# A change to a kernel

A Trainium2 kernel in raw Bass. Each change is traced through the code before it is run; then its result is given, and at the end why.

## The inputs

The reference program's inputs, by name, type and shape:

~~~text
L0_attn_x: float32 [2, 2048, 256]
L0_attn_ln1_w: float32 [256]
L0_attn_ln1_b: float32 [256]
L0_attn_ln2_w: float32 [256]
L0_attn_ln2_b: float32 [256]
L0_attn_in_proj_w: float32 [1024, 256]
L0_attn_conv_w: float32 [512, 1, 4]
L0_attn_conv_b: float32 [512]
L0_attn_x_proj_w: float32 [160, 512]
L0_attn_dt_proj_w: float32 [512, 128]
L0_attn_dt_proj_b: float32 [512]
L0_attn_A_log: float32 [512, 16]
L0_attn_D_skip: float32 [512]
L0_attn_out_proj_w: float32 [256, 512]
L0_attn_ff_proj_w: float32 [1024, 256]
L0_attn_ff_out_w: float32 [256, 512]
L0_ffn_router_w: float32 [256, 8]
L0_ffn_Wa: float32 [8, 256, 128]
L0_ffn_Wb: float32 [8, 128, 256]
~~~

## The kernel

This version passes the check below. Parts that the changes do not touch are left out, as marked.

~~~python
import math
from contextlib import ExitStack
import concourse.bass as bass
from concourse import mybir
B, L, DM, DI, S, TAPS, DTR, HID = 2, 2048, 256, 512, 16, 4, 128, 1024
NE, RANK = 8, 128
P = 128
T = 256
SUB = T // P
KM = DM // P
NJ = DI // P
NC = L // T
G = 4
NG = S // G
RINGG = 2
RA = 4
RC = 4
RX = 2
HALVES = 2
PAIR = NJ // HALVES
FILLS = S * HALVES
BANKS_BX = 3
F1 = HID // 2 // P
EPS = 1e-5
NORM_FLOOR = 1e-12
LIFT = 20
ONE_PASS_SUM = True
C_CONVW, C_CONVB, C_DTB, C_DSKIP, C_ALOG = 0, NJ * TAPS, NJ * TAPS + NJ, NJ * TAPS + 2 * NJ, NJ * TAPS + 3 * NJ
C_LN1W = C_ALOG + NJ * S
C_LN1B, C_LN2W, C_LN2B = C_LN1W + KM, C_LN1W + 2 * KM, C_LN1W + 3 * KM
NPAR = C_LN1W + 4 * KM
IN_UNITS = ["uT", "x0", "x1"]
DT_UNITS = ["low", "dt0", "dt1", "BT", "z0", "z1", "UT0", "UT1"]
BACK_UNITS = ["YG0", "YG1", "op", "vT", "G0", "G1", "A0", "A1", "fo", "xeT"]
TAIL_UNITS = ["rt", "cT", "wa0", "wa1", "wa2", "wa3", "wb"]
LINKS_IN = 1
LINKS_BACK = 2
LINKS_TAIL = 10
def count(per_step, step, k):
    c, b = step
    value = c * (2 * per_step) + (per_step * b + k)
    return max(value, 0) if isinstance(value, int) else value
def is_first(step):
    return isinstance(step[0], int) and step == (0, 0)
def is_last(step):
    return isinstance(step[0], int) and step == (NC - 1, B - 1)
def prev(step):
    c, b = step
    return (c, 0) if b else (c - 1, 1)
def bx_bank(fill):
    return fill % BANKS_BX
def bx_before(fill):
    return fill - BANKS_BX if fill >= BANKS_BX else (30, 31, 29)[fill] - FILLS
def h_slot(s):
    return s % 3 if s < S - 1 else 1
def h_before(s):
    if s == S - 1:
        return S - 3
    return s - 3 if s >= 3 else (12, 15, 14)[s] - S
def drive(eng, enter, ready, main, back, tail):
    def iteration(t, k, n, r, e):
        for s in range(S):
            if n:
                main(s, n, 0)
            if t:
                tail(s, t)
            if k:
                back(s, k)
            if r:
                ready(s, r)
            if e:
                enter(s, e)
            if n:
                main(s, n, 1)
    iteration(None, None, None, None, (0, 0))
    iteration(None, None, None, (0, 0), (0, 1))
    iteration(None, None, (0, 0), (0, 1), (1, 0))
    iteration(None, (0, 0), (0, 1), (1, 0), (1, 1))
    iteration((0, 0), (0, 1), (1, 0), (1, 1), (2, 0))
    iteration((0, 1), (1, 0), (1, 1), (2, 0), (2, 1))
    with eng.Fori(2, NC - 1) as c:
        iteration((c - 1, 0), (c - 1, 1), (c, 0), (c, 1), (c + 1, 0))
        iteration((c - 1, 1), (c, 0), (c, 1), (c + 1, 0), (c + 1, 1))
    iteration((NC - 2, 0), (NC - 2, 1), (NC - 1, 0), (NC - 1, 1), None)
    iteration((NC - 2, 1), (NC - 1, 0), (NC - 1, 1), None, None)
    iteration((NC - 1, 0), (NC - 1, 1), None, None, None)
    iteration((NC - 1, 1), None, None, None, None)
def mamba_moe(nc, x, params, w_in, w_x, w_dt, w_out, w_ff, w_fo, w_a, w_b, w_r, bc_scratch, cw_scratch, out):
    f32 = mybir.dt.float32
    ALU = mybir.AluOpType
    ACT = mybir.ActivationFunctionType
    X = mybir.AxisListType.X
# ... lines 93 to 95 left out
    with ctx:
        def sb(name, shape):
            return ctx.enter_context(nc.sbuf_tensor(name, shape, f32))
        def sem(name):
            return ctx.enter_context(nc.semaphore(name))
# ... lines 101 to 139 left out
        BT = sb("BT", [P, B, SUB, S])
        uTs = sb("uTs", [P, B, SUB, DI])
        sz = sb("sz", [P, B, SUB, DI])
        bxT = sb("bxT", [P, RX, SUB, DI])
        bC = sb("bC", [P, RINGG, G, T])
        dA = sb("dA", [P, RA, NJ, T])
        h = sb("h", [P, 3, NJ, T])
        hC = sb("hC", [P, RC, NJ, T])
        state = sb("state", [P, B, NJ, S])
        xb = sb("xb", [P, SUB, DM])
# ... lines 150 to 166 left out
        rden = sb("rden", [P, SUB])
        cw = sb("cw", [P, SUB, NE])
        cT = sb("cT", [NE, T])
        cbc = sb("cbc", [P, NE, T])
        u = sp_l
        hg = yg
        def pairs(half):
            return nx[:, half, 0:SUB * NE * NE].rearrange("p (j e f) -> p j e f", j=SUB, e=NE)
        gt, eq = pairs(0), pairs(1)
        psx = [ctx.enter_context(nc.psum_tensor(f"psx{i}", [P, PAIR, T], f32)) for i in range(BANKS_BX)]
        psy = [ctx.enter_context(nc.psum_tensor(f"psy{i}", [P, DI], f32)) for i in range(SUB)]
        psf = ctx.enter_context(nc.psum_tensor("psf", [P, 2, T], f32))
        psb = ctx.enter_context(nc.psum_tensor("psb", [P, 2, T], f32))
        pst = ctx.enter_context(nc.psum_tensor("pst", [P, 2, T], f32))
        loaded = {k: sem(f"loaded_{k}") for k in ("par", "in", "x", "dt", "out", "ff", "fo", "a", "b", "r")}
        ident_zero, ident_ready, skip_ready = sem("ident_zero"), sem("ident_ready"), sem("skip_ready")
        earlier_one, earlier_ready = sem("earlier_one"), sem("earlier_ready")
        consts_ready, state_zero, halo_zero = sem("consts_ready"), sem("state_zero"), sem("halo_zero")
        a_exp, a_ready, ln_one_ready = sem("a_exp"), sem("a_ready"), sem("ln_one_ready")
        filled_in, filled_dt, filled_back, filled_tail = (sem("filled_in"), sem("filled_dt"), sem("filled_back"),
                                                          sem("filled_tail"))
        xf_loaded, xb_loaded, xk_copied = sem("xf_loaded"), sem("xb_loaded"), sem("xk_copied")
        stats = [sem(f"stats{k}") for k in range(3)]
        lnv_done = [sem(f"lnv_done{k}") for k in range(4)]
        rstd_done = [sem(f"rstd_done{k}") for k in range(4)]
        var2_done = sem("var2_done")
        xn_done, un_done, uT_done = sem("xn_done"), sem("un_done"), sem("uT_done")
        halo_set, halo_kept, xm_done = sem("halo_set"), sem("halo_kept"), sem("xm_done")
        tap0_done, conv_tap, xc_done = sem("tap0_done"), sem("conv_tap"), sem("xc_done")
        low_done, bc_done, bc_stored = sem("low_done"), sem("bc_done"), sem("bc_stored")
        c_loaded = [sem(f"c_loaded{i}") for i in range(RINGG)]
        relu_done, sp_exp, sp_ln = sem("relu_done"), sem("sp_exp"), sem("sp_ln")
        sp_fix, sp_rest, dt_done, u_done = sem("sp_fix"), sem("sp_rest"), sem("dt_done"), sem("u_done")
        BT_done, uTs_done, z_copied, sz_done = sem("BT_done"), sem("uTs_done"), sem("z_copied"), sem("sz_done")
        bxT_done, bx_filled = sem("bxT_done"), sem("bx_filled")
        exp_done, scan_done, state_saved = sem("exp_done"), sem("scan_done"), sem("state_saved")
        hc_done, skip_added, y_summed = sem("hc_done"), sem("skip_added"), sem("y_summed")
        yg_done, yg_moved = sem("yg_done"), sem("yg_moved")
        x1_done, x1x_done, vn_done, vT_done = sem("x1_done"), sem("x1x_done"), sem("vn_done"), sem("vT_done")
        gate_done, hg_done = sem("gate_done"), sem("hg_done")
        x2_done, xe_done, eT_done = sem("x2_done"), sem("xe_done"), sem("eT_done")
        nrm_done, lnn_done, rn_done = sem("nrm_done"), sem("lnn_done"), sem("rn_done")
        lg_done, lgm_done, pr_done = sem("lg_done"), sem("lgm_done"), sem("pr_done")
        cw_done, cT_done, cw_stored, cbc_loaded = sem("cw_done"), sem("cT_done"), sem("cw_stored"), sem("cbc_loaded")
        hE_done, fin_done, out_stored = sem("hE_done"), sem("fin_done"), sem("out_stored")
        in_chain, back_chain, tail_chain = sem("in_chain"), sem("back_chain"), sem("tail_chain")
        def pcol(col):
            return par[:, col:col + 1]
        def in_fill(name, m):
            return count(len(IN_UNITS), m, IN_UNITS.index(name) + 1)
        def dt_fill(name, m):
            return count(len(DT_UNITS), m, DT_UNITS.index(name) + 1)
        def back_fill(name, m):
            return count(len(BACK_UNITS), m, BACK_UNITS.index(name) + 1)
        def tail_fill(name, m):
            return count(len(TAIL_UNITS), m, TAIL_UNITS.index(name) + 1)
        block = ctx.enter_context(nc.Block())
        @block.sync
        def _(sp):
            def flat(w):
                return w[:, :, :].rearrange("p k m -> p (k m)") if len(w.shape) == 3 else w[:, :]
            def value(v):
                if not isinstance(v, int):
                    sp.compute_val(v)
                return v
            def load_x(m):
                copied = value(count(1, m, 0))
                sp.wait_ge(xn_done, copied)
                sp.dma_start(xf[:, :, :], x_v[m[0], m[1]]).then_inc(xf_loaded, 16)
            sp.dma_start(par[:, :], params).then_inc(loaded["par"], 16)
            load_x((0, 0))
            for key, dst, src in (("in", w_in_sb, w_in), ("x", w_x_sb, w_x), ("dt", w_dt_sb, w_dt)):
                sp.dma_start(flat(dst), src).then_inc(loaded[key], 16)
            late = [("out", w_out_sb, w_out), ("ff", w_ff_sb, w_ff), ("fo", w_fo_sb, w_fo), ("r", w_r_sb, w_r),
                    ("a", w_a_sb, w_a), ("b", w_b_sb, w_b)]
            def load_c(m, g, multiplied):
                sp.wait_ge(hc_done, multiplied)
                sp.dma_start(bC[:, g % RINGG], bc_scratch[m[1]][g * G:(g + 1) * G, :].partition_broadcast(P)
                             ).then_inc(c_loaded[g % RINGG], 16)
            def enter(s, m):
                if s == 0 and not is_first(m):
                    load_x(m)
                if s == 15 and is_first(m):
                    for key, dst, src in late:
                        sp.dma_start(flat(dst), src).then_inc(loaded[key], 16)
            def ready(s, m):
                if s == 2:
                    spread, made = value(count(16 * NG // RINGG, m, -16 * NG // RINGG)), value(count(1, m, 1))
                    for i in range(RINGG):
                        sp.wait_ge(c_loaded[i], spread)
                    sp.wait_ge(bc_done, made)
                    sp.dma_start(bc_scratch[m[1]], bc[S:2 * S, :]).then_inc(bc_stored, 16)
                if s == 8:
                    gone, made = value(count(1, m, -1)), value(count(1, m, 1))
                    sp.wait_ge(x1_done, gone)
                    sp.wait_ge(xn_done, made)
                    sp.dma_start(xk[:, m[1]], xn[:, m[1]]).then_inc(xk_copied, 16)
                if s == 13:
                    stored = value(count(16, m, 16))
                    multiplied = value(count(S, m, G * (1 - RINGG)))
                    sp.wait_ge(bc_stored, stored)
                    load_c(m, 0, multiplied)
            def main(s, n, part):
                if part == 0 and s in (0, 4, 8):
                    load_c(n, 1 + s // 4, value(count(S, n, G * (2 + s // 4 - RINGG))))
            def back(s, m):
                if s == 1:
                    added = value(count(1, m, 0))
                    sp.wait_ge(x2_done, added)
                    sp.dma_start(xb[:, :, :], x_v[m[0], m[1]]).then_inc(xb_loaded, 16)
            def tail(s, m):
                if s == 6:
                    spread, made = value(count(16, m, 0)), value(count(1, m, 1))
                    stored, weighed = value(count(16, m, 16)), value(count(len(TAIL_UNITS), m, 0))
                    sp.wait_ge(cbc_loaded, spread)
                    sp.wait_ge(cT_done, made)
                    sp.dma_start(cw_scratch, cT[:, :]).then_inc(cw_stored, 16)
                    sp.wait_ge(cw_stored, stored)
                    sp.wait_ge(filled_tail, weighed)
                    sp.dma_start(cbc[:, :, :], cw_scratch.partition_broadcast(P)).then_inc(cbc_loaded, 16)
                if s == 14:
                    sp.wait_ge(loaded["par"], 16)
                    done = value(count(1, m, 1))
                    sp.wait_ge(fin_done, done)
                    sp.dma_start(out_v[m[0], m[1]], x2[:, m[1]]).then_inc(out_stored, 16)
            drive(sp, enter, ready, main, back, tail)
            sp.wait_ge(out_stored, 16 * B * NC)
        @block.gpsimd
        def _(pool):
            nc.gpsimd.memset(ident[:, :], 0.0).then_inc(ident_zero, 1)
            pool.wait_ge(ident_zero, 1)
            nc.gpsimd.affine_select(out=ident[:, :], in_=ident[:, :], compare_op=ALU.not_equal, fill=1.0,
                                    base=0, pattern=[[-1, P]], channel_multiplier=1).then_inc(ident_ready, 1)
            nc.gpsimd.memset(earlier[:, :, :], 1.0).then_inc(earlier_one, 1)
            pool.wait_ge(earlier_one, 1)
            nc.gpsimd.affine_select(out=earlier[:, :, :], in_=earlier[:, :, :], compare_op=ALU.is_gt, fill=0.0,
                                    base=0, pattern=[[1, NE], [-1, NE]], channel_multiplier=0
                                    ).then_inc(earlier_ready, 1)
            nc.gpsimd.memset(state[:, :, :, :], 0.0).then_inc(state_zero, 1)
            nc.gpsimd.memset(halo[:, :, :, :], 0.0).then_inc(halo_zero, 1)
            pool.wait_ge(ident_ready, 1)
            pool.wait_ge(loaded["par"], 16)
            for j in range(NJ):
                last = nc.gpsimd.tensor_scalar(skip[:, j, :], ident[:, :], pcol(C_DSKIP + j), None, ALU.mult)
            last.then_inc(skip_ready, 1)
            def value(v):
                if not isinstance(v, int):
                    pool.compute_val(v)
                return v
            def normalise(k, dst, src, done):
                for j in range(SUB):
                    last = nc.gpsimd.tensor_scalar(dst[:, j, :], src[:, j, :], mv[k][:, j, 0:1],
                                                   rstd[k + 1][:, j:j + 1], ALU.subtract, ALU.mult)
                last.then_inc(done, 1)
            def enter(s, m):
                b = m[1]
                if s == 2:
                    copied, scaled = value(count(16, m, -16)), value(count(1, m, 1))
                    pool.wait_ge(ident_ready, 1)
                    pool.wait_ge(xk_copied, copied)
                    pool.wait_ge(rstd_done[0], scaled)
                    for j in range(SUB):
                        last = nc.gpsimd.tensor_scalar(xn[:, b, j, :], xf[:, j, :], mv[0][:, j, 0:1],
                                                       rstd[0][:, j:j + 1], ALU.subtract, ALU.mult)
                    last.then_inc(xn_done, 1)
                    turned = value(count(len(IN_UNITS), m, 1 - len(IN_UNITS)))
                    pool.wait_ge(ident_ready, 1)
                    pool.wait_ge(filled_in, turned)
                    pool.wait_ge(rstd_done[1], scaled)
                    pool.wait_ge(xn_done, scaled)
                    for j in range(SUB):
                        last = nc.gpsimd.tensor_scalar(un[:, j, :], xn[:, b, j, :], rstd[1][:, j:j + 1], None, ALU.mult)
                    last.then_inc(un_done, 1)
            def ready(s, m):
                b = m[1]
                if s == 5:
                    pool.wait_ge(sp_fix, count(1, m, 1))
                    nc.gpsimd.tensor_tensor(sp_l[:, :, :], sp_l[:, :, :], sp_e[:, :, :], ALU.subtract
                                            ).then_inc(sp_rest, 1)
                    pool.wait_ge(relu_done, count(2, m, 2))
                    pool.wait_ge(sp_rest, count(1, m, 1))
                    nc.gpsimd.tensor_tensor(dt[:, b], dt[:, b], sp_l[:, :, :], ALU.add).then_inc(dt_done, 1)
                if s == 6:
                    pool.wait_ge(dt_done, count(1, m, 1))
                    pool.wait_ge(xc_done, count(1, m, 1))
                    nc.gpsimd.tensor_tensor(u[:, :, :], dt[:, b], xc[:, b], ALU.mult).then_inc(u_done, 1)
                if s in (14, 15):
                    weigh_u(s - 14, m)
            def weigh_u(s, n):
                turned = value(count(FILLS, n, HALVES * (s - RX + 1)))
                if s == 0:
                    tokens, inputs = value(count(1, n, 1)), value(count(2, n, 2))
                pool.wait_ge(ident_ready, 1)
                if s == 0:
                    pool.wait_ge(BT_done, tokens)
                    pool.wait_ge(uTs_done, inputs)
                pool.wait_ge(bx_filled, turned)
                for j in range(SUB):
                    last = nc.gpsimd.tensor_scalar(bxT[:, s % RX, j, :], uTs[:, n[1], j, :], BT[:, n[1], j, s:s + 1],
                                                   None, ALU.mult)
                last.then_inc(bxT_done, 1)
            def main(s, n, part):
                if part == 0 and s + 2 < S:
                    weigh_u(s + 2, n)
                if part == 1:
                    g = s // G
                    pool.wait_ge(scan_done, count(FILLS, n, HALVES * (s + 1)))
                    if s % G == 0:
                        pool.wait_ge(c_loaded[g % RINGG], count(16 * NG // RINGG, n, 16 * (g // RINGG + 1)))
                    pool.wait_ge(y_summed, count(S, n, s + 1 - RC))
                    nc.gpsimd.tensor_tensor(hC[:, s % RC], h[:, h_slot(s)],
                                            bC[:, g % RINGG, s % G:s % G + 1, :].to_broadcast([P, NJ, T]),
                                            ALU.mult).then_inc(hc_done, 1)
            def back(s, m):
                if s == 6:
                    pool.wait_ge(xb_loaded, count(16, m, 16))
                    pool.wait_ge(x1_done, count(1, m, 1))
                    nc.gpsimd.tensor_tensor(xb[:, :, :], x1[:, :, :], xb[:, :, :], ALU.add).then_inc(x1x_done, 1)
                    weighed, scaled = value(count(1, m, 0)), value(count(1, m, 1))
                    pool.wait_ge(ident_ready, 1)
                    pool.wait_ge(cw_done, weighed)
                    pool.wait_ge(rstd_done[2], scaled)
                    normalise(1, nx, x1, vn_done)
                if s == 14:
                    turned, scaled = value(back_fill("vT", m)), value(count(1, m, 1))
                    pool.wait_ge(ident_ready, 1)
                    pool.wait_ge(filled_back, turned)
                    pool.wait_ge(rstd_done[3], scaled)
                    normalise(2, nx, x2[:, m[1]], xe_done)
            drive(pool, enter, ready, main, back, lambda s, m: None)
        @block.scalar
        def _(act):
            def use_log_exp():
                nc.scalar.preload_act_table_set("natural_log_exp_and_others")
            act.wait_ge(loaded["par"], 16)
            act.wait_ge(consts_ready, 3)
            nc.scalar.preload_act_table_set("natural_log")
            nc.scalar.activation(ln_one[:, :], one_c[:, :], ACT.Ln).then_inc(ln_one_ready, 1)
            use_log_exp()
            nc.scalar.activation(neg_a[:, :, :], par[:, C_ALOG:C_ALOG + NJ * S].rearrange("p (j s) -> p j s", s=S),
                                 ACT.Exp).then_inc(a_exp, 1)
            def inv_std(k, var, m):
                nc.scalar.activation(lnv[k][:, :], var, ACT.Ln, bias=eps_c[:, :]).then_inc(lnv_done[k], 1)
                act.wait_ge(lnv_done[k], count(1, m, 1))
                return nc.scalar.activation(rstd[k][:, :], lnv[k][:, :], ACT.Exp, scale=-0.5)
            def enter(s, m):
                b = m[1]
                if s == 1:
                    act.wait_ge(stats[0], count(1, m, 1))
                    inv_std(0, mv[0][:, :, 1], m)
                    nc.scalar.activation(ivar[:, :], lnv[0][:, :], ACT.Exp, scale=-1.0).then_inc(rstd_done[0], 1)
                    act.wait_ge(rstd_done[0], count(1, m, 1))
                    for j in range(SUB):
                        last = nc.scalar.activation(var2[:, j:j + 1], mv[0][:, j, 1:2], ACT.Identity,
                                                    scale=ivar[:, j:j + 1])
                    last.then_inc(var2_done, 1)
                    act.wait_ge(var2_done, count(1, m, 1))
                    inv_std(1, var2[:, :], m).then_inc(rstd_done[1], 1)
                if s == 3:
                    act.wait_ge(filled_in, in_fill("uT", m))
                    for k in range(KM):
                        last = nc.scalar.activation(uT[:, b, k, :], psf[:, k, :], ACT.Identity, scale=pcol(C_LN1W + k),
                                                    bias=pcol(C_LN1B + k))
                    last.then_inc(uT_done, 1)
                if s == 4:
                    if is_first(m):
                        act.wait_ge(halo_zero, 1)
                    act.wait_ge(conv_tap, count(NJ * (TAPS - 1), m, 0))
                    nc.scalar.activation(xm[:, :, 0:TAPS - 1], halo[:, b], ACT.Copy).then_inc(halo_set, 1)
                if s in (4, 5):
                    i = s - 4
                    act.wait_ge(filled_in, in_fill(f"x{i}", m))
                    for k in range(2):
                        j = 2 * i + k
                        nc.scalar.activation(acc[:, j, :], psf[:, k, :], ACT.Identity,
                                             scale=pcol(C_CONVW + j * TAPS + TAPS - 1), bias=pcol(C_CONVB + j)
                                             ).then_inc(tap0_done, 1)
                    nc.scalar.activation(xm[:, 2 * i:2 * i + 2, TAPS - 1:], psf[:, :, :], ACT.Copy).then_inc(xm_done, 1)
                if s == 6:
                    act.wait_ge(xm_done, count(2, m, 2))
                    act.wait_ge(halo_set, count(1, m, 1))
                    nc.scalar.activation(halo[:, b], xm[:, :, T:T + TAPS - 1], ACT.Copy).then_inc(halo_kept, 1)
                if s == 9:
                    act.wait_ge(skip_added, count(1, m, -1))
                    act.wait_ge(conv_tap, count(NJ * (TAPS - 1), m, NJ * (TAPS - 1)))
                    nc.scalar.activation(xc[:, b, :, :], acc[:, :, :], ACT.Silu).then_inc(xc_done, 1)
                    if isinstance(m[0], int) and m[0] == 0:
                        use_log_exp()
            def ready(s, m):
# ... lines 456 to 502 left out
            def decay(s, n):
                if s == 0:
                    act.wait_ge(dt_done, count(1, n, 1))
                    if is_first(n):
                        act.wait_ge(a_ready, 1)
                act.wait_ge(scan_done, count(FILLS, n, HALVES * (s + 1 - RA)))
                for j in range(NJ):
                    last = nc.scalar.activation(dA[:, s % RA, j, :], dt[:, n[1], j, :], ACT.Exp,
                                                scale=neg_a[:, j, s:s + 1])
                last.then_inc(exp_done, 1)
            def keep_state(s, n):
                act.wait_ge(scan_done, count(FILLS, n, HALVES * (s + 1)))
                nc.scalar.activation(state[:, n[1], :, s:s + 1], h[:, h_slot(s), :, T - 1:T], ACT.Copy
                                     ).then_inc(state_saved, 1)
            def gate(i, m):
                act.wait_ge(filled_back, back_fill(f"G{i}", m))
                nc.scalar.activation(hg[:, 2 * i:2 * i + 2, :], psb[:, :, :], ACT.Silu).then_inc(gate_done, 1)
            def main(s, n, part):
                if part == 0 and s > 0:
                    keep_state(s - 1, n)
                if part == 1:
                    if s == 9:
                        if not is_first(n):
                            gate(1, prev(n))
                        use_log_exp()
                    if s + 2 < S:
                        decay(s + 2, n)
            def back(s, m):
                if s == 0:
                    keep_state(S - 1, m)
                if s in (3, 4):
                    i = s - 3
                    act.wait_ge(filled_back, back_fill(f"YG{i}", m))
                    nc.scalar.activation(yg[:, 2 * i:2 * i + 2, :], (psb, pst)[i][:, :, :], ACT.Copy).then_inc(yg_moved, 1)
                if s == 6:
                    act.wait_ge(stats[1], count(1, m, 1))
                    inv_std(2, mv[1][:, :, 1], m).then_inc(rstd_done[2], 1)
                if s == 7:
                    act.wait_ge(filled_back, back_fill("vT", m))
                    for k in range(KM):
                        last = nc.scalar.activation(nT[:, k, :], psb[:, k, :], ACT.Identity, scale=pcol(C_LN2W + k),
                                                    bias=pcol(C_LN2B + k))
                    last.then_inc(vT_done, 1)
                if s == 9:
                    gate(0, m)
                    if is_last(m):
                        gate(1, m)
                        use_log_exp()
                if s == 14:
                    act.wait_ge(stats[2], count(1, m, 1))
                    inv_std(3, mv[2][:, :, 1], m).then_inc(rstd_done[3], 1)
                if s == 15:
                    act.wait_ge(filled_back, back_fill("xeT", m))
                    act.wait_ge(filled_tail, count(len(TAIL_UNITS), m, 0))
                    nc.scalar.activation(eT[:, :, :], pst[:, :, :], ACT.Copy).then_inc(eT_done, 1)
# ... lines 558 to 572 left out
        def _(dve):
# ... lines 574 to 578 left out
            dve.wait_ge(a_exp, 1)
            nc.vector.tensor_scalar(neg_a[:, :, :], neg_a[:, :, :], -1.0, None, ALU.mult).then_inc(a_ready, 1)
            dve.wait_ge(state_zero, 1)
            links = {"in": 0, "back": 0, "tail": 0}
            chains = {"in": (in_chain, LINKS_IN), "back": (back_chain, LINKS_BACK), "tail": (tail_chain, LINKS_TAIL)}
            def link(which, m, ins):
                chain, per = chains[which]
                links[which] = links[which] % per + 1
                ins.then_inc(chain, 1)
                dve.wait_ge(chain, count(per, m, links[which]))
            def norm_stats(k, src, which, m):
                for j in range(SUB):
                    last = nc.vector.bn_stats(bn[k][:, j, :], src[:, j, :])
                link(which, m, last)
                nc.vector.memset(pause[:, :], 0.0)
                for j in range(SUB):
                    last = nc.vector.bn_aggr(mv[k][:, j, :], bn[k][:, j, :])
                last.then_inc(stats[k], 1)
            def conv_at(tap, j):
                return (tap - 1) * NJ + j
            def enter(s, m):
                if s == 0:
                    dve.wait_ge(un_done, count(1, m, 0))
                    dve.wait_ge(xf_loaded, count(16, m, 16))
                    norm_stats(0, xf, "in", m)
                if s in (6, 7, 8):
                    tap = s - 5
                    k = TAPS - 1 - tap
                    for j in range(NJ):
                        if tap == 1:
                            dve.wait_ge(xm_done, count(2, m, j // 2 + 1))
                            dve.wait_ge(halo_set, count(1, m, 1))
                            dve.wait_ge(tap0_done, count(NJ, m, j + 1))
                        else:
                            dve.wait_ge(conv_tap, count(NJ * (TAPS - 1), m, conv_at(tap - 1, j) + 1))
                        nc.vector.scalar_tensor_tensor(out=acc[:, j, :], in0=xm[:, j, k:k + T],
                                                       scalar=pcol(C_CONVW + j * TAPS + k), in1=acc[:, j, :],
                                                       op0=ALU.mult, op1=ALU.add).then_inc(conv_tap, 1)
            def ready(s, m):
                if s == 4:
                    dve.wait_ge(sp_ln, count(1, m, 1))
                    nc.vector.scalar_tensor_tensor(out=sp_l[:, :, :], in0=sp_l[:, :, :], scalar=ln_one[:, :],
                                                   in1=sp_e[:, :, :], op0=ALU.subtract, op1=ALU.add)
                    nc.vector.tensor_scalar(sp_e[:, :, :], sp_e[:, :, :], 1.0, -1.0, ALU.add, ALU.add
                                            ).then_inc(sp_fix, 1)
            def main(s, n, part):
                b, r = n[1], h_slot(s)
                if part == 1:
                    dve.wait_ge(exp_done, count(S, n, s + 1))
                    dve.wait_ge(hc_done, count(S, n, h_before(s) + 1))
                    dve.wait_ge(state_saved, count(S, n, h_before(s) + 1))
                    for i in range(HALVES):
                        fill = HALVES * s + i
                        dve.wait_ge(bx_filled, count(FILLS, n, fill + 1))
                        for k in range(PAIR):
                            j = PAIR * i + k
                            last = nc.vector.tensor_tensor_scan(h[:, r, j, :], dA[:, s % RA, j, :],
                                                                psx[bx_bank(fill)][:, k, :], state[:, b, j, s:s + 1],
                                                                ALU.mult, ALU.add)
                        last.then_inc(scan_done, 1)
            def back(s, m):
                b = m[1]
                if s == 2:
                    dve.wait_ge(y_summed, count(S, m, S))
                    dve.wait_ge(sz_done, count(1, m, 1))
                    for j in range(SUB):
                        nc.vector.tensor_tensor(ygt[:, j, :], psy[j][:, :], sz[:, b, j, :], ALU.mult).then_inc(yg_done, 1)
                if s == 5:
                    dve.wait_ge(filled_back, back_fill("op", m))
                    dve.wait_ge(xk_copied, count(16, m, 16))
                    nc.vector.tensor_tensor(x1[:, :, :], xk[:, b], psb[:, :, :], ALU.add).then_inc(x1_done, 1)
                    dve.wait_ge(x1_done, count(1, m, 1))
                    norm_stats(1, x1, "back", m)
                if s in (11, 12):
                    i = s - 11
                    dve.wait_ge(gate_done, count(2, m, i + 1))
                    dve.wait_ge(filled_back, back_fill(f"A{i}", m))
                    nc.vector.tensor_tensor(hg[:, 2 * i:2 * i + 2, :], hg[:, 2 * i:2 * i + 2, :], psb[:, :, :],
                                            ALU.mult).then_inc(hg_done, 1)
                if s == 13:
                    dve.wait_ge(filled_back, back_fill("fo", m))
                    dve.wait_ge(x1x_done, count(1, m, 1))
                    dve.wait_ge(out_stored, count(16, m, -16))
                    nc.vector.tensor_tensor(x2[:, b], xb[:, :, :], psb[:, :, :], ALU.add).then_inc(x2_done, 1)
                    dve.wait_ge(x2_done, count(1, m, 1))
                    norm_stats(2, x2[:, b], "back", m)
            def tail(s, m):
                b = m[1]
                if s == 0:
                    dve.wait_ge(rstd_done[3], count(1, m, 1))
                    link("tail", m, nc.vector.scalar_tensor_tensor(out=nrm[:, 0, :], in0=mv[2][:, :, 1],
                                                                   scalar=float(DM), in1=rstd[3][:, :], op0=ALU.mult,
                                                                   op1=ALU.mult))
                    link("tail", m, nc.vector.tensor_tensor(nrm[:, 1, :], nrm[:, 0, :], rstd[3][:, :], ALU.mult))
                    nc.vector.tensor_scalar(nrm[:, 2, :], nrm[:, 1, :], NORM_FLOOR * NORM_FLOOR, None, ALU.max
                                            ).then_inc(nrm_done, 1)
                if s == 2:
                    dve.wait_ge(filled_tail, tail_fill("rt", m))
                    dve.wait_ge(rn_done, count(1, m, 1))
                    for j in range(SUB):
                        last = nc.vector.tensor_scalar(lg[:, j, :], pst[:, 0, j * NE:(j + 1) * NE], rn[:, j:j + 1], None,
                                                       ALU.mult)
                    last.then_inc(lg_done, 1)
                    dve.wait_ge(lg_done, count(1, m, 1))
                    link("tail", m, nc.vector.reduce_max(mx[:, :], lg[:, :, :], X))
                    nc.vector.tensor_tensor(lgm[:, :, :], lg[:, :, :], mx[:, :].unsqueeze(2).to_broadcast([P, SUB, NE]),
                                            ALU.subtract).then_inc(lgm_done, 1)
                if s == 3:
                    dve.wait_ge(pr_done, count(1, m, 1))
                    p_j = pr[:, :, :].unsqueeze(2).to_broadcast([P, SUB, NE, NE])
                    p_e = pr[:, :, :].unsqueeze(3).to_broadcast([P, SUB, NE, NE])
                    nc.vector.tensor_tensor(gt, p_j, p_e, ALU.is_gt)
                    link("tail", m, nc.vector.tensor_tensor(eq, p_j, p_e, ALU.is_equal))
                    if is_first(m):
                        dve.wait_ge(earlier_ready, 1)
                    link("tail", m, nc.vector.tensor_tensor(eq, eq,
                                                            earlier[:, :, :].unsqueeze(1).to_broadcast([P, SUB, NE, NE]),
                                                            ALU.mult))
                    link("tail", m, nc.vector.tensor_tensor(gt, gt, eq, ALU.add))
                    link("tail", m, nc.vector.reduce_sum(rank[:, :, :], gt, X))
                if s == 4:
                    link("tail", m, nc.vector.scalar_tensor_tensor(out=psel[:, :, :], in0=rank[:, :, :], scalar=1.5,
                                                                   in1=pr[:, :, :], op0=ALU.is_lt, op1=ALU.mult))
                    link("tail", m, nc.vector.reduce_sum(den[:, :], psel[:, :, :], X))
                    link("tail", m, nc.vector.reciprocal(rden[:, :], den[:, :]))
                    dve.wait_ge(filled_tail, count(len(TAIL_UNITS), m, 0))
                    nc.vector.tensor_tensor(cw[:, :, :], psel[:, :, :], rden[:, :].unsqueeze(2).to_broadcast([P, SUB, NE]),
                                            ALU.mult).then_inc(cw_done, 1)
                if s in (8, 9, 10, 11):
                    i = s - 8
# ... lines 709 to 711 left out
                    nc.vector.tensor_tensor(cbc[:, 2 * i:2 * i + 2, :], cbc[:, 2 * i:2 * i + 2, :], pst[:, :, :],
                                            ALU.mult).then_inc(hE_done, 1)
                if s == 14:
                    dve.wait_ge(filled_tail, tail_fill("wb", m))
# ... lines 716 to 718 left out
        def _(pe):
            mm = nc.tensor.matmul
            pe.wait_ge(ident_ready, 1)
            def value(v):
                if not isinstance(v, int):
                    pe.compute_val(v)
                return v
            def transposes(dst, src):
                for k in range(KM):
                    for j in range(SUB):
                        last = nc.tensor.transpose(dst[:, k, j * P:(j + 1) * P], src[:, j, k * P:(k + 1) * P], ident[:, :])
                return last
            def project(dst, w, rhs, kt, cols):
                for i, c in enumerate(cols):
                    for k in range(kt):
                        last = mm(dst[:, i, :], w[:, k, c:c + P], rhs[:, k, :], start=k == 0, stop=k == kt - 1)
                return last
            def project_tokens(dst, lhs, w, kt, halves=range(SUB)):
                for j in halves:
                    for k in range(kt):
                        last = mm(dst[:, j, :], lhs[:, k, j * P:(j + 1) * P], w[:, k, :], start=k == 0, stop=k == kt - 1)
                return last
            def first(m, key):
                if is_first(m):
                    pe.wait_ge(loaded[key], 16)
            def enter(s, m):
                b = m[1]
                if s == 3:
                    pe.wait_ge(relu_done, count(2, m, 0))
                    pe.wait_ge(un_done, count(1, m, 1))
                    transposes(psf, un).then_inc(filled_in, 1)
                if s == 4:
                    first(m, "in")
                    pe.wait_ge(uT_done, count(1, m, 1))
                    project(psf, w_in_sb, uT[:, b], KM, [0, P]).then_inc(filled_in, 1)
                if s == 5:
                    pe.wait_ge(xm_done, count(2, m, 1))
                    project(psf, w_in_sb, uT[:, b], KM, [2 * P, 3 * P]).then_inc(filled_in, 1)
            def ready(s, m):
# ... lines 758 to 776 left out
                if s == 6:
                    moved = value(count(2, m, 2 if is_last(m) else 4))
                    pe.wait_ge(ident_ready, 1)
                    pe.wait_ge(relu_done if is_last(m) else xm_done, moved)
                    for j in range(SUB):
                        last = nc.tensor.transpose(psf[:, 0, j * S:(j + 1) * S], bc[0:S, j * P:(j + 1) * P], ident[0:S, 0:S])
# ... lines 783 to 799 left out
            def step_sizes(i):
                for k in range(2):
                    j = 2 * i + k
                    last = mm(psf[:, k, :], w_dt_sb[:, j * P:(j + 1) * P], low[:, :], start=True, stop=True)
                return last
            def gate_inputs(j, b):
                for k in range(KM):
                    last = mm(psf[:, :, :].rearrange("p k t -> p (k t)"), uT[:, b, k, j * P:(j + 1) * P],
                              w_in_sb[:, k, DI:2 * DI], start=k == 0, stop=k == KM - 1)
                return last
            def turn_u(j):
                flat = psf[:, :, :].rearrange("p k t -> p (k t)")
                for i in range(NJ):
                    last = nc.tensor.transpose(flat[:, i * P:(i + 1) * P], u[:, i, j * P:(j + 1) * P], ident[:, :])
                return last
            def fill_bx(s, i, n):
                fill = HALVES * s + i
                if i == 0:
                    pe.wait_ge(bxT_done, count(S, n, s + 1))
                pe.wait_ge(scan_done, count(FILLS, n, bx_before(fill) + 1))
                for k in range(PAIR):
                    c = (PAIR * i + k) * P
                    for j in range(SUB):
                        last = nc.tensor.transpose(psx[bx_bank(fill)][:, k, j * P:(j + 1) * P],
                                                   bxT[:, s % RX, j, c:c + P], ident[:, :])
                last.then_inc(bx_filled, 1)
            def add_skip(n):
                if is_first(n):
                    pe.wait_ge(skip_ready, 1)
                pe.wait_ge(yg_done, count(2, n, 0))
                for j in range(SUB):
                    for i in range(NJ):
                        last = mm(psy[j][:, i * P:(i + 1) * P], xc[:, n[1], i, j * P:(j + 1) * P], skip[:, i, :],
                                  start=i == 0, stop=False, skip_group_check=True)
                last.then_inc(skip_added, 1)
            def sum_states(s, n):
                pe.wait_ge(hc_done, count(S, n, s + 1))
                for j in range(SUB):
                    for i in range(NJ):
                        last = mm(psy[j][:, i * P:(i + 1) * P], hC[:, s % RC, i, j * P:(j + 1) * P], ident[:, :],
                                  is_transpose=ONE_PASS_SUM, start=False, stop=s == S - 1, skip_group_check=True)
                last.then_inc(y_summed, 1)
            def main(s, n, part):
                if s + 1 < S:
                    fill_bx(s + 1, part, n)
                if part == 1:
                    if s == 2:
                        add_skip(n)
                    if s >= 2:
                        sum_states(s - 2, n)
            def back(s, m):
                if s in (0, 1):
                    sum_states(S - 2 + s, m)
                if s == 3:
                    pe.wait_ge(x2_done, count(1, m, 0))
                    pe.wait_ge(yg_done, count(2, m, 2))
                    turn_y(0, psb).then_inc(filled_back, 1)
                    pe.wait_ge(lg_done, count(1, m, 0))
                    turn_y(1, pst).then_inc(filled_back, 1)
                if s == 4:
                    first(m, "out")
                    pe.wait_ge(yg_moved, count(2, m, 2))
                    project_tokens(psb, yg, w_out_sb, NJ).then_inc(filled_back, 1)
                if s == 7:
                    pe.wait_ge(x1_done, count(1, m, 1))
                    pe.wait_ge(vn_done, count(1, m, 1))
                    transposes(psb, nx).then_inc(filled_back, 1)
                if s == 8:
                    first(m, "ff")
                    pe.wait_ge(vT_done, count(1, m, 1))
                    project(psb, w_ff_sb, nT, KM, [HID // 2, HID // 2 + P]).then_inc(filled_back, 1)
                if s == 9:
                    pe.wait_ge(gate_done, count(2, m, 1))
                    project(psb, w_ff_sb, nT, KM, [HID // 2 + 2 * P, HID // 2 + 3 * P]).then_inc(filled_back, 1)
                if s == 10:
                    pe.wait_ge(gate_done, count(2, m, 2))
                    project(psb, w_ff_sb, nT, KM, [0, P]).then_inc(filled_back, 1)
                if s == 11:
                    pe.wait_ge(hg_done, count(2, m, 1))
                    project(psb, w_ff_sb, nT, KM, [2 * P, 3 * P]).then_inc(filled_back, 1)
                if s == 12:
                    first(m, "fo")
                    pe.wait_ge(hg_done, count(2, m, 2))
                    project_tokens(psb, hg, w_fo_sb, F1).then_inc(filled_back, 1)
                if s == 15:
                    pe.wait_ge(fin_done, count(1, m, 0))
                    pe.wait_ge(xe_done, count(1, m, 1))
                    transposes(pst, nx).then_inc(filled_back, 1)
            def turn_y(i, dst):
                for k in range(2):
                    c = (2 * i + k) * P
                    for j in range(SUB):
                        last = nc.tensor.transpose(dst[:, k, j * P:(j + 1) * P], ygt[:, j, c:c + P], ident[:, :])
                return last
            def tail(s, m):
# ... lines 895 to 902 left out
                if s == 5:
                    if not is_last(m):
                        pe.wait_ge(yg_moved, count(2, m, 4))
                    pe.wait_ge(cw_done, count(1, m, 1))
# ... lines 907 to 909 left out
                if s in (7, 8, 9, 10):
                    i = s - 7
                    first(m, "a")
                    if i == 0:
                        pe.wait_ge(cT_done, count(1, m, 1))
                    else:
                        pe.wait_ge(hE_done, count(NE // 2, m, i))
                    project(pst, w_a_sb, eT, KM, [2 * i * RANK, (2 * i + 1) * RANK]).then_inc(filled_tail, 1)
# ... lines 918 to 924 left out
def kernel(**inputs):
# ... lines 926 to 928 left out
    def get(name):
        return np.asarray(inputs[name])
    def tiles(w):
        k, m = w.shape
        return np.ascontiguousarray(w.reshape(k // P, P, m).transpose(1, 0, 2).reshape(P, -1))
    def columns(v):
        return tiles(v.reshape(v.shape[0], -1))
# ... lines 936 to 955 left out
    aps = {k: nc.dram_tensor(f"in_{k}", a.shape, f32, kind="ExternalInput").ap() for k, a in arrays.items()}
    bc_scratch = [nc.dram_tensor(f"bc_scratch{i}", (S, T), f32, kind="Internal").ap() for i in range(B)]
    cw_scratch = nc.dram_tensor("cw_scratch", (NE, T), f32, kind="Internal").ap()
    out = nc.dram_tensor("out_0", (B, L, DM), f32, kind="ExternalOutput").ap()
# ... lines 960 to 964 left out
~~~

## The check

Each version is built for the chip and then run in the instruction-level simulator with its race detector on. The run must end, and the outputs must be finite and agree with the reference within bounds. A version can fail by a data race, a semaphore race, a deadlock, NaN or inf, wrong values, a read of memory that it has not written, or a refusal by the build. The simulator fills memory that was never written with NaN and refuses most reads of bytes that still belong to an earlier tile. The race detector takes semaphore waits and drains, with what follows from them, as order. Queue order serves between TensorE's matmuls and transposes, except in the row-tile case below; on another engine it does not order a compute instruction's write after an earlier compute instruction's read, whatever the distance. It also counts as data races, when nothing orders them, two engines on one PSUM bank and 32-partition quadrant, reads included; two matmuls from different row tiles of one tiling mode into one bank and quadrant; and two Pool instructions in which different Q7 cores both read or both write the same 16 partitions, the cores being counted from each operand's start partition. A wait on an engine's compute instruction covers its earlier compute instructions. Most reads of SBUF or PSUM bytes last written under another tensor's name are refused, padding included.

## Change 1, to the kernel above

~~~diff
--- before.py
+++ after.py
@@ -24,6 +24,7 @@
 EPS = 1e-5
 NORM_FLOOR = 1e-12
 LIFT = 20
+DVE_STATES = (3, 7, 11, 15)
 ONE_PASS_SUM = True
 C_CONVW, C_CONVB, C_DTB, C_DSKIP, C_ALOG = 0, NJ * TAPS, NJ * TAPS + NJ, NJ * TAPS + 2 * NJ, NJ * TAPS + 3 * NJ
 C_LN1W = C_ALOG + NJ * S
@@ -51,6 +52,9 @@
     return fill % BANKS_BX
 def bx_before(fill):
     return fill - BANKS_BX if fill >= BANKS_BX else (30, 31, 29)[fill] - FILLS
+def weighed(s):
+    on_dve = sum(k <= s for k in DVE_STATES)
+    return s + 1 - on_dve, on_dve
 def h_slot(s):
     return s % 3 if s < S - 1 else 1
 def h_before(s):
@@ -200,7 +204,8 @@
         BT_done, uTs_done, z_copied, sz_done = sem("BT_done"), sem("uTs_done"), sem("z_copied"), sem("sz_done")
         bxT_done, bx_filled = sem("bxT_done"), sem("bx_filled")
         exp_done, scan_done, state_saved = sem("exp_done"), sem("scan_done"), sem("state_saved")
-        hc_done, skip_added, y_summed = sem("hc_done"), sem("skip_added"), sem("y_summed")
+        hc_pool, hc_dve = sem("hc_pool"), sem("hc_dve")
+        skip_added, y_summed = sem("skip_added"), sem("y_summed")
         yg_done, yg_moved = sem("yg_done"), sem("yg_moved")
         x1_done, x1x_done, vn_done, vT_done = sem("x1_done"), sem("x1x_done"), sem("vn_done"), sem("vT_done")
         gate_done, hg_done = sem("gate_done"), sem("hg_done")
@@ -240,7 +245,7 @@
             late = [("out", w_out_sb, w_out), ("ff", w_ff_sb, w_ff), ("fo", w_fo_sb, w_fo), ("r", w_r_sb, w_r),
                     ("a", w_a_sb, w_a), ("b", w_b_sb, w_b)]
             def load_c(m, g, multiplied):
-                sp.wait_ge(hc_done, multiplied)
+                sp.wait_ge(hc_dve, multiplied)
                 sp.dma_start(bC[:, g % RINGG], bc_scratch[m[1]][g * G:(g + 1) * G, :].partition_broadcast(P)
                              ).then_inc(c_loaded[g % RINGG], 16)
             def enter(s, m):
@@ -263,12 +268,12 @@
                     sp.dma_start(xk[:, m[1]], xn[:, m[1]]).then_inc(xk_copied, 16)
                 if s == 13:
                     stored = value(count(16, m, 16))
-                    multiplied = value(count(S, m, G * (1 - RINGG)))
+                    multiplied = value(count(NG, m, 1 - RINGG))
                     sp.wait_ge(bc_stored, stored)
                     load_c(m, 0, multiplied)
             def main(s, n, part):
                 if part == 0 and s in (0, 4, 8):
-                    load_c(n, 1 + s // 4, value(count(S, n, G * (2 + s // 4 - RINGG))))
+                    load_c(n, 1 + s // 4, value(count(NG, n, 2 + s // 4 - RINGG)))
             def back(s, m):
                 if s == 1:
                     added = value(count(1, m, 0))
@@ -368,7 +373,7 @@
             def main(s, n, part):
                 if part == 0 and s + 2 < S:
                     weigh_u(s + 2, n)
-                if part == 1:
+                if part == 1 and s not in DVE_STATES:
                     g = s // G
                     pool.wait_ge(scan_done, count(FILLS, n, HALVES * (s + 1)))
                     if s % G == 0:
@@ -376,7 +381,7 @@
                     pool.wait_ge(y_summed, count(S, n, s + 1 - RC))
                     nc.gpsimd.tensor_tensor(hC[:, s % RC], h[:, h_slot(s)],
                                             bC[:, g % RINGG, s % G:s % G + 1, :].to_broadcast([P, NJ, T]),
-                                            ALU.mult).then_inc(hc_done, 1)
+                                            ALU.mult).then_inc(hc_pool, 1)
             def back(s, m):
                 if s == 6:
                     pool.wait_ge(xb_loaded, count(16, m, 16))
@@ -625,7 +630,9 @@
                 b, r = n[1], h_slot(s)
                 if part == 1:
                     dve.wait_ge(exp_done, count(S, n, s + 1))
-                    dve.wait_ge(hc_done, count(S, n, h_before(s) + 1))
+                    by_pool, by_dve = weighed(h_before(s) % S)
+                    dve.wait_ge(hc_pool, count(S - NG, n, by_pool - (0 if h_before(s) >= 0 else S - NG)))
+                    dve.wait_ge(hc_dve, count(NG, n, by_dve - (0 if h_before(s) >= 0 else NG)))
                     dve.wait_ge(state_saved, count(S, n, h_before(s) + 1))
                     for i in range(HALVES):
                         fill = HALVES * s + i
@@ -636,6 +643,16 @@
                                                                 psx[bx_bank(fill)][:, k, :], state[:, b, j, s:s + 1],
                                                                 ALU.mult, ALU.add)
                         last.then_inc(scan_done, 1)
+                    if s in DVE_STATES:
+                        weigh_h(s, n)
+            def weigh_h(s, n):
+                g = s // G
+                dve.wait_ge(scan_done, count(FILLS, n, HALVES * (s + 1)))
+                dve.wait_ge(c_loaded[g % RINGG], count(16 * NG // RINGG, n, 16 * (g // RINGG + 1)))
+                dve.wait_ge(y_summed, count(S, n, s + 1 - RC))
+                nc.vector.tensor_tensor(hC[:, s % RC], h[:, h_slot(s)],
+                                        bC[:, g % RINGG, s % G:s % G + 1, :].to_broadcast([P, NJ, T]),
+                                        ALU.mult).then_inc(hc_dve, 1)
             def back(s, m):
                 b = m[1]
                 if s == 2:
@@ -833,7 +850,11 @@
                                   start=i == 0, stop=False, skip_group_check=True)
                 last.then_inc(skip_added, 1)
             def sum_states(s, n):
-                pe.wait_ge(hc_done, count(S, n, s + 1))
+                by_pool, by_dve = weighed(s)
+                if s in DVE_STATES:
+                    pe.wait_ge(hc_dve, count(NG, n, by_dve))
+                else:
+                    pe.wait_ge(hc_pool, count(S - NG, n, by_pool))
                 for j in range(SUB):
                     for i in range(NJ):
                         last = mm(psy[j][:, i * P:(i + 1) * P], hC[:, s % RC, i, j * P:(j + 1) * P], ident[:, :],
~~~

### Trace

1. The hunks, in order.
- Constant `DVE_STATES = (3, 7, 11, 15)`: the last state of each group of G = 4.
- Function `weighed(s)`: returns (Pool products, DVE products) through state s.
- Semaphore `hc_done` becomes `hc_pool` and `hc_dve`.
- SP `load_c`: waits on `hc_dve` instead of `hc_done`; buffer bC, 2 slots.
- SP `ready` s=13 and `main` s=0, 4, 8: counts now use NG = 4 per step.
- Pool `main` part 1: skips states 3, 7, 11, 15; increments `hc_pool`.
- DVE `main`: two waits replace one before the scan; new `weigh_h` reads h and bC and writes hC.
- PE `sum_states`: waits on one of the two semaphores.

2. `weighed` by hand. `weighed(0)` = (1, 0), `weighed(3)` = (3, 1), `weighed(12)` = (10, 3), `weighed(15)` = (12, 4). Pool increments `hc_pool` 12 times a step and S - NG = 12; DVE increments `hc_dve` 4 times. Could a local name hide the function? SP `tail` and Pool `back` bind a local `weighed`, but neither calls the function; DVE `main` and PE `sum_states` do not bind it.

3. The DVE waits before a scan. At s=0, `h_before` is 12 - 16 = -4, and -4 % 16 = 12, so the waits are `count(12, n, 10 - 12)` and `count(4, n, 3 - 4)`: ten Pool and three DVE products of the previous step. State 12 is the tenth Pool product, so slot 0 is free. At s=1, -1 maps to 15, and both offsets are 0: the whole previous step. At s=5, `h_before` is 2, giving 3 and 0. At s=15, it is 13, giving 11 and 3. Each covers the last reader of the h slot, so the h reuse closes.

4. `weigh_h` operands. It reads `h[:, h_slot(s)]` after `dve.wait_ge(scan_done, count(FILLS, n, HALVES * (s + 1)))`, so the same-engine read-after-write carries a semaphore; the Trainium skill says the pipeline drain alone does not make that safe. bC is awaited at `16 * (g // RINGG + 1)`, that is 16, 16, 32, 32 for groups 0 to 3. All operands are fp32 in SBUF with start partition 0, which VectorE may read and write. The destination hC slot is s % 4 = 3 always; `y_summed` >= s + 1 - RC is 0, 4, 8, 12 within the step, so PE has read the old content.

5. Deadlock? DVE at s=7 needs `y_summed` >= 4, which is `sum_states(3)`, issued by PE at `main(5, part 1)` after `hc_dve` >= 1, produced at s=3. At s=15 it needs `sum_states(11)`, issued at PE s=13, with `hc_dve` >= 3 produced at s=11. PE's fills up to state 15 are issued by s=14 and need only earlier scans. No cycle appears here.

6. PE counts. `sum_states(2)` waits `hc_pool` >= 3 in the step; `sum_states(3)` waits `hc_dve` >= 1; `sum_states(4)` waits `hc_pool` >= 4, the product of state 4. Each waits for the producer of its own slot. This closes.

7. SP reload of bC. Take n = (0, 0). At `main` s=4, `load_c(n, 2, count(NG, n, 1))` waits `hc_dve` >= 1 and then writes `bC[:, 0]`. Group 0, in the same slot, is read by Pool at s=0, 1, 2 and by DVE at s=3. Formerly the wait was for four products in `hc_done`, all on Pool. Does `hc_dve` = 1 imply that Pool has finished states 1 and 2?

8. What precedes DVE's product for state 3:
- Its scan waits `hc_pool` >= 1, as `h_before(3)` = 0: state 0 only.
- Scan 2 waits on `h_before(2)` = -2 and scan 1 on -1, both clamped to 0 in the first step.
- `y_summed` >= 0 adds nothing.
- `bx_filled` >= 8 reaches PE's `fill_bx(3, 1)`, at `main(2, 1)` before `sum_states(0)`. Its `bxT_done` wait is for `weigh_u(3)`, which Pool issues at `main(1, 0)`, before its state 1 product at `main(1, 1)`.
- `exp_done` >= 4 is ACT's `decay(3)` at `main(1, 1)`, whose scan wait is for zero further steps; `state_saved` >= 1 is state 0.
None of these is a Pool instruction after state 2's product.

9. Could another SP or DVE wait close it? Pool's `enter` at s=2 (`xn_done`, `un_done`) comes after the product for state 1, so a wait on it could cover state 1, but state 2's product is issued later, in `main(2, 1)`. The first Pool instruction after it is `weigh_u(5)` at `main(3, 0)`, which PE awaits only in `fill_bx(5, 0)` at `main(4, 0)`. SP has at s=2 the `c_loaded` and `bc_done` waits, at s=3 none in the printed callbacks, and at s=4 reaches `load_c` first. In the first main iteration `tail` and `back` are None, so their waits are absent too. Some of `ready` on ACT and PE is left out; the DVE chain to `hc_dve` reaches ACT only to s=1 and PE only to `fill_bx(3, 1)`, so those lines at later s cannot serve it.

10. The finding: Pool's read of `bC[:, 0, 2:3, :]` for state 2 and the DMA write into `bC[:, 0]` are on unordered paths. Pool's read needs only scan 2, and DVE may run scan 3 and its product meanwhile, since slot 0 of h is a different one from slot 2. The engines are independent processors ordered only by semaphores, as the Trainium skill's big-picture page states, so nothing else closes it.

11. The remaining reloads. At s=8, group 3 goes to slot 1 after `hc_dve` >= 2. DVE at s=7 waits `hc_pool` for `h_before(7)` = 4 and `y_summed` >= 4, which is state 3; Pool states 5 and 6 are open by the same reasoning. The s=13 load for the next step waits three DVE products and has the same weak cover for state 10.

12. Semaphore race on `c_loaded`? The increment for group 2 follows `hc_dve` = 1, which follows DVE's own wait for 16 and, through `hc_pool` >= 1, Pool's wait at s=0. Both waits are ordered before the next increment, so this closes.

13. Weighing: values may even come out right when Pool is quick, but the detector judges by order, and the unordered pair at the first group 2 load stands on every schedule. No build refusal or deadlock was found ahead of it. The forecast is a data race on bC between the SP load and Pool's products.

Verdict before the run: it fails with a data race (chance of passing: 4 in 100).

### Result

The version failed with a data race.

~~~text
RaceCondition: Single-core race (core 0)
WRITE(bC) without proper synchronization with prior op READ(bC) which is Pool instruction #36, but this WRITE is only synchronized with Pool instructions through #35. The current op is SDMA packets on HWDGE queue of SP (qSPDynamicHW) engines 0,1,2,3,4,5,6,7,8,9,10,11,12,13,14,15 (#18 on engine 0).
Prior Instruction I-456 :  PL TensorTensor wait:S[y_summed]>=0 out=[dt.float32@hC_set+1024:[[4096, 128], [1, 1024]]] in=[dt.float32@h_set+1024:[[3072, 128], [1, 1024]], dt.float32@bC_set+256:[[2048, 128], [0, 4], [1, 256]]] op=AluOpType.mult  update:S[hc_pool]++1
Current Instruction I-85 :  SP DMACopy wait:S[hc_dve]>=1 out=[dt.float32@bC_set:[[2048, 128], [1, 1024]]] in=[dt.float32@bc_scratch0_set+2048:[[0, 128], [1, 1024]]] queue=qSPDynamicHW mode=Copy oob_is_err=True cce_op=AluOpType.bypass single_packet=False ant_dge_precooked=True  update:S[c_loaded0]+=16
~~~

## Trying a fix

Steps 7 to 10 found it. I-85 writes bC slot 0 after only hc_dve >= 1. Pool #36, I-456, reads offset 256, state 1; cover ends at #35. Step 11 names the other loads. Every reload needs hc_pool too; waiting in load_c leaves DVE's scans unheld.

~~~diff
--- before.py
+++ after.py
@@ -246,5 +246,7 @@
                     ("a", w_a_sb, w_a), ("b", w_b_sb, w_b)]
             def load_c(m, g, multiplied):
+                pooled = value(count(S - NG, m, (G - 1) * (g + 1 - RINGG)))
                 sp.wait_ge(hc_dve, multiplied)
+                sp.wait_ge(hc_pool, pooled)
                 sp.dma_start(bC[:, g % RINGG], bc_scratch[m[1]][g * G:(g + 1) * G, :].partition_broadcast(P)
                              ).then_inc(c_loaded[g % RINGG], 16)
~~~

Each group has G - 1 = 3 Pool products. Loads of groups 0 to 3 now wait for -3, 0, 3 and 6 counted from the step, so both readers of the overwritten slot are finished. Those products need no later SP load, so no deadlock appears. The new risks are the extra computed register value in the SP loop and a second lost order in a left-out part; both look small. Chance of passing: 90 in 100.

The patched version passed the check.

The run confirms that a Pool wait in `load_c` cures the fault; no chip ran it. "Step 11 names the other loads" omits group 1's at s=0. "leaves DVE's scans unheld" is too broad: scans keep their own `hc_pool` waits, and `weigh_h` awaits `c_loaded`. A wait for Pool in `weigh_h` before its product is an untested alternative.

## Why change 1 failed

A DMA that reuses a buffer must be ordered after every engine's last read of it. `hc_done` did that alone while all four products of a group were on Pool; the split left `load_c` with DVE's part.

A chip could be harmed: the code leaves the order open, and the Trainium skill's big-picture page calls unsynced access a real hazard. DVE running ahead lets the DMA replace C rows before Pool multiplies by them (not run).

The trace in hindsight. The forecast of a data race on bC was right. Steps 7 and 8 decided it. Two clauses are inexact. Step 5 says that PE's fills need only earlier scans, but `fill_bx` with i == 0 also waits for `bxT_done`, Pool's `weigh_u`; its finding of no deadlock stands, as the patched version passed. Step 8 gives `fill_bx(3, 1)` a `bxT_done` wait that the code has in `fill_bx(3, 0)`, earlier on PE; its conclusion is unchanged. Step 10 features state 2, while the message names state 1, which step 7 also asked about; both reads are open. Step 9 allowed that a wait on `enter` might cover state 1; the result shows that none does at this load, and for the reported pair it removes the doubt about left-out `ready` lines. The later loads of step 11 rest partly on left-out lines; step 11 passes over the group 1 load at s=0, where state 14's read of slot 1 is likewise uncovered by the printed DVE waits. The patched version adds the Pool wait to all of them.

To carry over. When one engine's series of products is split over two engines with a semaphore each, check every wait that stood for the whole series, especially a DMA that reuses a buffer both engines read: the last product on one engine does not by itself prove the earlier ones on the other.
